# A change to a kernel

A Trainium2 kernel in raw Bass. Each change is traced through the code before it is run; then its result is given, and at the end why.

## The inputs

From the reference program:

~~~python
kernel_name = 'mk_metaformer_d1_conv_nchw512_r4_ecfa96'
~~~

The reference program's inputs, by name, type and shape:

~~~text
x: float32 [4, 128, 16, 16]
L0_conv_norm_g: float32 [128]
L0_conv_norm_b: float32 [128]
L0_conv_in_proj_w: float32 [128, 32]
L0_conv_conv_w: float32 [64, 4]
L0_conv_conv_b: float32 [64]
L0_conv_x_proj_w: float32 [34, 64]
L0_conv_dt_proj_w: float32 [64, 2]
L0_conv_dt_proj_b: float32 [64]
L0_conv_A_log: float32 [64, 16]
L0_conv_D_param: float32 [64]
L0_conv_out_proj_w: float32 [32, 64]
L0_conv_proj_w: float32 [128, 128]
L0_conv_proj_b: float32 [128]
L0_conv_skip_scale: float32 [1]
L0_ffn_router_w: float32 [16, 128]
L0_ffn_gate_w: float32 [16, 128, 256]
L0_ffn_up_w: float32 [16, 128, 256]
L0_ffn_down_w: float32 [16, 256, 128]
~~~

## The kernel

This version passes the check below.

~~~python
from contextlib import ExitStack
import numpy as np
import concourse.bass as bass
from concourse import mybir
P = 128
BATCH, C, T = 4, 128, 256
CHUNKS, DM, DI = 4, 32, 64
PAIRS = CHUNKS // 2
NS = 16
RANK = 2
TAPS = 4
E, F = 16, 256
FH = F // P
HALVES = 2
N = BATCH * T // HALVES
GROUPS = HALVES * PAIRS
DTK = 2 * RANK + 1
LN2 = float(np.log(2.0))
LOG1P = (2.00000001, 0.66666317, 0.40024839, 0.27961494, 0.28174741)
BLK = N // P
EPS_IN, EPS = 1e-6, 1e-5
WCH = 2
CHUNKS_W = 2 * E // WCH
SCAN0, SCAN1 = 0, PAIRS * NS
STEPS = GROUPS * NS
POOL0 = 3 * NS
POOL_SLOTS = 20
PIECES = 9
F32, F32R, U32 = mybir.dt.float32, mybir.dt.float32r, mybir.dt.uint32
ALU, ACT = mybir.AluOpType, mybir.ActivationFunctionType
COLS = {}
_at = 0
for _name, _width in (("norm_g", 1), ("norm_b", 1), ("proj_b", 1), ("skip", 1), ("conv_w", TAPS), ("conv_b", 1),
                      ("D", 1), ("A_log", NS), ("in_x", P), ("in_z", P), ("bc", P), ("dt_in", 2 * RANK),
                      ("dt_out", P), ("out", 2 * DM), ("proj", P), ("router", E)):
    COLS[_name] = (_at, _at + _width)
    _at += _width
NPACK = _at
def build(nc, x, params, gate_w, up_w, down_w, out):
    with ExitStack() as ctx:
        def sb(name, shape, dt=F32):
            return ctx.enter_context(nc.sbuf_tensor(name, shape, dt))
        bank = [ctx.enter_context(nc.psum_tensor(f"bank{i}", [P, N], F32)) for i in range(8)]
        DECAY = (0, 1)
        STATE_SUM = (7, 6, 7)
        BACK = ((4, 5, 6), (0, 1, 2))
        YSUM, SPREAD = 6, 7
        def b_bank(k):
            return (2, 5)[k % 2] if k < SCAN1 - 2 else 2
        def c_bank(k):
            return (3, 4)[k % 2] if k < SCAN1 - 2 else 3
        def gate_bank(k, f):
            return 0 if k >= E and f else 4
        def up_bank(k, f):
            return 1 if k >= E and f else 5
        X = sb("X", [P, HALVES, N])
        par = sb("par", [P, NPACK])
        W_hi = [sb("Wg_hi", [P, E, F], F32R), sb("Wu_hi", [P, E, F], F32R)]
        W_lo = [sb("Wg_lo", [P, E, F], F32R), sb("Wu_lo", [P, E, F], F32R)]
        Wd = sb("Wd", [P, E, FH, C])
        mean_w = sb("mean_w", [P, P])
        var_in_w = sb("var_in_w", [P, P])
        cst = sb("cst", [P, 4])
        ident = sb("ident", [P, P])
        iota_e = sb("iota_e", [P, BLK, E])
        sel = sb("sel", [P, NS, P], F32R)
        sel_e = sb("sel_e", [P // 2, E, P], F32R)
        A = sb("A", [P, NS])
        xm = sb("xm", [P, HALVES, N])
        sq = sb("sq", [P, HALVES, N])
        chk = sb("chk", [P, HALVES, N])
        xc = sb("xc", [P, GROUPS, N])
        zs = sb("zs", [P, GROUPS, N])
        dt = sb("dt", [P, GROUPS, N])
        dtx = sb("dtx", [P, GROUPS, N])
        BC = sb("BC", [P, GROUPS, N], F32R)
        y = sb("y", [P, GROUPS, N])
        ring = sb("ring", [P, 3 + 2 + 2 + 3, N])
        u, Bs, h, hc = ring[:, 0:3], ring[:, 3:5], ring[:, 5:7], ring[:, 7:10]
        L = sb("L", [P, BLK, E])
        top = sb("top", [P, BLK, 8])
        topi = sb("topi", [P, BLK, 8], U32)
        topf = sb("topf", [P, BLK, 2])
        w01 = sb("w01", [P, BLK, 2])
        e1 = sb("e1", [P, BLK, 1])
        oh = sb("oh", [P, 2, BLK, E])
        cpad = sb("cpad", [P, BLK, P // 2])
        CE = sb("CE", [P // 2, HALVES, N], F32R)
        tn_hi = sb("tn_hi", [P, HALVES, N], F32R)
        tn_lo = sb("tn_lo", [P, HALVES, N], F32R)
        xs_hi = sb("xs_hi", [P, 2, N], F32R)
        xs_lo = sb("xs_lo", [P, 2, N], F32R)
        xs = xc[:, 0, :]
        th = dt[:, 0:FH]
        hid = (y[:, 0:FH], zs[:, 0:FH])
        tn = xm
        dtr = ring[0:DTK, 5:5 + GROUPS]
        lr = ring[:, 0:GROUPS]
        lw = dtx
        sel_tmp = y[:].rearrange("p g n -> p (g n)")
        sel_e_tmp = dt[0:64].rearrange("p g n -> p (g n)")
        stage = (ring[:, 4], ring[:, 9])
        eps_in, eps, zero, mln2 = (cst[:, i:i + 1] for i in range(4))
        def p(name):
            a, b = COLS[name]
            return par[:, a:b]
        names = ("x_in0 x_in1 par_in wd_in const0 const1 ident_r sel0 sel1 sel_r sele_r A_r cen_r sq_r mean_r var_r ln_r "
                 "rstd_r norm_r chk_r xi_r z_r conv_r xc_r zs_r bc_r dtraw_r dtr_r dtp_r bch_r bcl_r abs_r lz_r lw_r "
                 "lq_r lp_r dt_r dtx_r pB pC Bs_r dA_r u_r scan_r hc_r red_r acc_r yg_r y_r op_r y2_r y3_r "
                 "pj_r x1_r tn_r tnh_r tnl_r lg_r L_r top_r topi_r topf_r dif_r ex_r sum_r w0_r w1_r eq_r ow_r ce_r "
                 "tr_r ceh_r cel_r ceb_r xs_r xsh_r xsl_r g_r up_r th_r m_r hid_r yd_r res_r out_d "
                 "w_hi w_lo").split() + [f"w_in{c}" for c in range(CHUNKS_W)]
        S = {n: ctx.enter_context(nc.semaphore(n)) for n in names}
        def acc_count(k):
            return sum(1 for i in range(POOL0, k) if i % NS)
        def beside(slot):
            steps = [i for i in range(POOL_SLOTS) if i % 5 != 4]
            if slot in steps:
                return POOL0 + steps.index(slot)
            return STEPS if slot == POOL_SLOTS else None
        def back_pieces(e):
            first = POOL_SLOTS // FH + 1
            i, room = e - first, E - first
            return range(PIECES * i // room, PIECES * (i + 1) // room) if i >= 0 else ()
        block = ctx.enter_context(nc.Block())
        @block.sync
        def _(sp):
            for hb in range(HALVES):
                sp.dma_start(X[:, hb, :].rearrange("p (b t) -> p b t", t=T),
                             x[2 * hb:2 * hb + 2].rearrange("b c t -> c b t")).then_inc(S[f"x_in{hb}"], 16)
            for c in range(CHUNKS_W):
                if c >= 2:
                    sp.wait_ge(S["w_lo"], c - 1)
                src = (gate_w, up_w)[c * WCH // E][c * WCH % E:c * WCH % E + WCH]
                sp.dma_start(stage[c % 2].rearrange("p (e f) -> p e f", f=F), src.rearrange("e h f -> h e f"))\
                    .then_inc(S[f"w_in{c}"], 16)
                if c == 3:
                    sp.dma_start(Wd[:], down_w.rearrange("e (f p) h -> p e f h", p=P)).then_inc(S["wd_in"], 16)
            for hb in range(HALVES):
                sp.wait_ge(S["res_r"], hb + 1)
                sp.dma_start(out[2 * hb:2 * hb + 2].rearrange("b c t -> c b t"),
                             X[:, hb, :].rearrange("p (b t) -> p b t", t=T)).then_inc(S["out_d"], 16)
            sp.wait_ge(S["out_d"], 16 * HALVES)
        @block.gpsimd
        def _(pool):
            g = nc.gpsimd
            g.memset(mean_w[:], 1.0 / C).then_inc(S["const0"], 1)
            g.memset(var_in_w[:], (1.0 + EPS) / C).then_inc(S["const0"], 1)
            for i, value in enumerate((EPS_IN * EPS, EPS, 0.0, -LN2)):
                g.memset(cst[:, i:i + 1], value).then_inc(S["const0"], 1)
            g.memset(sel_tmp, 0.0).then_inc(S["sel0"], 1)
            pool.wait_ge(S["sel0"], 1)
            for q in range(4):
                v = sel_tmp[32 * q:32 * q + 32, :].rearrange("r (s j d) -> r s j d", s=NS, j=2)
                g.affine_select(out=v, in_=v, compare_op=ALU.not_equal, fill=1.0, base=0,
                                pattern=[[-1, NS], [-NS, 2], [0, DI]], channel_multiplier=1).then_inc(S["sel1"], 1)
            pool.wait_ge(S["sel1"], 4)
            g.memset(dtr, 1.0).then_inc(S["const1"], 1)
            g.memset(cpad[:], 0.0).then_inc(S["const1"], 1)
            g.iota(iota_e[:], pattern=[[0, BLK], [1, E]], base=0, channel_multiplier=0,
                   allow_small_or_imprecise_dtypes=True).then_inc(S["const1"], 1)
            g.memset(ident[:], 0.0).then_inc(S["sel0"], 1)
            pool.wait_ge(S["sel0"], 2)
            g.affine_select(out=ident[:], in_=ident[:], compare_op=ALU.not_equal, fill=1.0, base=0,
                            pattern=[[-1, P]], channel_multiplier=1).then_inc(S["ident_r"], 1)
            g.memset(sel_e_tmp, 0.0).then_inc(S["sel0"], 1)
            pool.wait_ge(S["sel0"], 3)
            for part in range(2):
                v = sel_e_tmp[32 * part:32 * part + E, :].rearrange("r (e m) -> r e m", e=E)
                g.affine_select(out=v, in_=v, compare_op=ALU.not_equal, fill=0.5, base=0,
                                pattern=[[-1, E], [0, P]], channel_multiplier=1).then_inc(S["sel1"], 1)
            pool.wait_ge(S["sel1"], 6)
            def split_rest(c):
                pool.wait_ge(S["w_hi"], c + 1)
                w, es = c * WCH // E, slice(c * WCH % E, c * WCH % E + WCH)
                g.tensor_tensor(W_lo[w][:, es], stage[c % 2].rearrange("p (e f) -> p e f", f=F),
                                W_hi[w][:, es].bitcast(F32), ALU.subtract).then_inc(S["w_lo"], 1)
            for c in range(CHUNKS_W):
                split_rest(c)
            for gr in range(GROUPS):
                pool.wait_ge(S["dt_r"], gr + 1)
                g.tensor_tensor(dtx[:, gr, :], dt[:, gr, :], xc[:, gr, :], ALU.mult).then_inc(S["dtx_r"], 1)
            def scan_input(k):
                pool.wait_ge(S["Bs_r"], k + 1)
                if k >= 3:
                    pool.wait_ge(S["scan_r"], 2 * (k - 2))
                g.tensor_tensor(u[:, k % 3], dtx[:, k // NS, :], Bs[:, k % 2], ALU.mult).then_inc(S["u_r"], 1)
            def add_state(k):
                if k > POOL0:
                    pool.wait_ge(S["hc_r"], k + 1)
                    pool.wait_ge(S["acc_r"], acc_count(k))
                    g.tensor_tensor(y[:, k // NS, :], y[:, k // NS, :], hc[:, k % 3], ALU.add).then_inc(S["acc_r"], 1)
            def split_scaled(k):
                pool.wait_ge(S["xsh_r"], k + 1)
                if k >= 2:
                    pool.wait_ge(S["up_r"], FH * (k - 1))
                g.tensor_tensor(xs_lo[:, k % 2, :], xs, xs_hi[:, k % 2, :].bitcast(F32), ALU.subtract)\
                    .then_inc(S["xsl_r"], 1)
            pool.wait_ge(S["dtx_r"], GROUPS)
            for k in range(SCAN0, POOL0):
                scan_input(k)
            split_scaled(0)
            for slot in range(FH * E):
                k = beside(slot)
                if k is not None:
                    if k < STEPS:
                        scan_input(k)
                    add_state(k - 1)
                if slot % FH == 0 and slot // FH + 1 < E:
                    split_scaled(slot // FH + 1)
            for e in range(E):
                split_scaled(E + e)
        @block.scalar
        def _(act):
            a = nc.scalar
            act.dma_start(par[:], params).then_inc(S["par_in"], 16)
            a.preload_act_table_set("natural_log_exp_and_others")
            act.wait_ge(S["par_in"], 16)
            act.wait_ge(S["const0"], 6)
            a.activation(A[:], p("A_log"), ACT.Exp, bias=zero).then_inc(S["A_r"], 1)
            def square(hb, n):
                act.wait_ge(S["cen_r"], n + 1)
                a.activation(sq[:, hb, :], xm[:, hb, :], ACT.Square, bias=zero).then_inc(S["sq_r"], 1)
            def inverse_std(hb, n, b, bias):
                act.wait_ge(S["var_r"], n + 1)
                a.activation(sq[:, hb, :], bank[b][:], ACT.Ln, bias=bias).then_inc(S["ln_r"], 1)
                act.wait_ge(S["ln_r"], n + 1)
                a.activation(sq[:, hb, :], sq[:, hb, :], ACT.Exp, scale=-0.5, bias=zero).then_inc(S["rstd_r"], 1)
            def round_weights(c):
                act.wait_ge(S[f"w_in{c}"], 16)
                w, es = c * WCH // E, slice(c * WCH % E, c * WCH % E + WCH)
                a.activation(W_hi[w][:, es], stage[c % 2].rearrange("p (e f) -> p e f", f=F), ACT.Copy)\
                    .then_inc(S["w_hi"], 1)
            for hb in range(HALVES):
                square(hb, hb)
            for hb in range(HALVES):
                inverse_std(hb, hb, 2 + hb, eps_in)
            a.preload_act_table_set("silu_and_others")
            round_weights(0)
            round_weights(1)
            for gr in range(GROUPS):
                act.wait_ge(S["z_r"], gr + 1)
                a.activation(zs[:, gr, :], bank[gr][:], ACT.Silu, bias=zero).then_inc(S["zs_r"], 1)
            for gr in range(GROUPS):
                act.wait_ge(S["conv_r"], TAPS * GROUPS - GROUPS + gr + 1)
                a.activation(xc[:, gr, :], y[:, gr, :], ACT.Silu, bias=p("conv_b")).then_inc(S["xc_r"], 1)
            a.preload_act_table_set("sigmoid_and_others")
            for c in range(2, 8):
                round_weights(c)
            act.wait_ge(S["const1"], 3)
            for gr in range(GROUPS):
                act.wait_ge(S["dtraw_r"], gr + 1)
                a.activation(dtr[0:2 * RANK, gr, :], bank[gr][0:2 * RANK, :], ACT.Copy).then_inc(S["dtr_r"], 1)
                act.wait_ge(S["bc_r"], gr + 1)
                a.activation(BC[:, gr, :], bank[4 + gr][:], ACT.Copy).then_inc(S["bch_r"], 1)
            for gr in range(GROUPS):
                act.wait_ge(S["dtp_r"], gr + 1)
                act.wait_ge(S["sele_r"], 1)
                a.activation(dt[:, gr, :], bank[gr][:], ACT.Abs, bias=zero).then_inc(S["abs_r"], 1)
                act.wait_ge(S["abs_r"], gr + 1)
                a.activation(dt[:, gr, :], dt[:, gr, :], ACT.Sigmoid, scale=-1.0, bias=mln2).then_inc(S["lz_r"], 1)
                act.wait_ge(S["lz_r"], gr + 1)
                a.activation(lw[:, gr, :], dt[:, gr, :], ACT.Square, bias=zero).then_inc(S["lw_r"], 1)
            a.preload_act_table_set("natural_log_exp_and_others")
            for c in range(8, CHUNKS_W):
                round_weights(c)
            def copy_b(k):
                act.wait_ge(S["pB"], k + 1)
                if k >= 2:
                    act.wait_ge(S["u_r"], k - 1)
                a.activation(Bs[:, k % 2], bank[b_bank(k)][:], ACT.Copy).then_inc(S["Bs_r"], 1)
            def decay(k):
                if k >= 2:
                    act.wait_ge(S["scan_r"], 2 * (k - 1))
                s = k % NS
                a.activation(bank[DECAY[k % 2]][:], dt[:, k // NS, :], ACT.Exp, scale=A[:, s:s + 1], bias=zero)\
                    .then_inc(S["dA_r"], 1)
            def scan_step(k):
                decay(k)
                if k + 2 < STEPS:
                    copy_b(k + 2)
            act.wait_ge(S["A_r"], 2)
            act.wait_ge(S["dt_r"], GROUPS)
            act.wait_ge(S["w_lo"], CHUNKS_W)
            copy_b(0)
            copy_b(1)
            for k in range(SCAN0, SCAN1):
                scan_step(k)
            def back(hb, i):
                bk = BACK[hb]
                if i == 2:
                    square(hb, HALVES + 2 * hb)
                if i in (3, 6):
                    a.preload_act_table_set("natural_log_exp_and_others")
                if i == 3:
                    inverse_std(hb, HALVES + 2 * hb, bk[2], eps)
                if i == 5:
                    square(hb, HALVES + 2 * hb + 1)
                if i == 6:
                    inverse_std(hb, HALVES + 2 * hb + 1, bk[2], eps)
                    act.wait_ge(S["tn_r"], hb + 1)
                    a.activation(tn_hi[:, hb, :], tn[:, hb, :], ACT.Copy).then_inc(S["tnh_r"], 1)
                if i == 7:
                    act.wait_ge(S["dif_r"], hb + 1)
                    a.activation(e1[:], e1[:], ACT.Exp, bias=zero).then_inc(S["ex_r"], 1)
                if i == 8:
                    act.wait_ge(S["tr_r"], BLK * (hb + 1))
                    a.activation(CE[:, hb, :], bank[bk[1]][0:64, :], ACT.Copy).then_inc(S["ceh_r"], 1)
            def round_scaled(k):
                act.wait_ge(S["xs_r"], k + 1)
                if k >= 2:
                    act.wait_ge(S["up_r"], FH * (k - 1))
                a.activation(xs_hi[:, k % 2, :], xs, ACT.Copy).then_inc(S["xsh_r"], 1)
            def gate_tanh(k, f):
                act.wait_ge(S["g_r"], FH * k + f + 1)
                if k:
                    act.wait_ge(S["hid_r"], FH * (k - 1) + f + 1)
                a.activation(th[:, f, :], bank[gate_bank(k, f)][:], ACT.Tanh, scale=0.5, bias=zero).then_inc(S["th_r"], 1)
            for k in range(SCAN1, POOL0):
                scan_step(k)
                if k % 2:
                    back(0, (k - SCAN1) // 2)
            back(0, PIECES - 1)
            a.preload_act_table_set("exp_and_others")
            round_scaled(0)
            for k in range(HALVES * E):
                for f in range(FH):
                    gate_tanh(k, f)
                    j = beside(FH * k + f)
                    if j is not None and j < STEPS:
                        scan_step(j)
                    if f == 0 and k + 1 < HALVES * E and k != E - 1:
                        round_scaled(k + 1)
                if k < E:
                    for i in back_pieces(k):
                        back(1, i)
                if k == E - 1:
                    round_scaled(E)
        @block.vector
        def _(dve):
            v = nc.vector
            def centre(hb, n, b, src):
                dve.wait_ge(S["mean_r"], n + 1)
                v.tensor_tensor(xm[:, hb, :], src, bank[b][:], ALU.subtract).then_inc(S["cen_r"], 1)
            def scale(hb, n, name="norm_r"):
                dve.wait_ge(S["rstd_r"], n + 1)
                v.tensor_tensor(xm[:, hb, :], xm[:, hb, :], sq[:, hb, :], ALU.mult).then_inc(S[name], 1)
            for hb in range(HALVES):
                centre(hb, hb, hb, X[:, hb, :])
            dve.wait_ge(S["sel1"], 4)
            v.tensor_copy(sel[:].rearrange("p s m -> p (s m)"), sel_tmp).then_inc(S["sel_r"], 1)
            dve.wait_ge(S["A_r"], 1)
            v.tensor_scalar(A[:], A[:], -1.0, None, ALU.mult).then_inc(S["A_r"], 1)
            for hb in range(HALVES):
                scale(hb, hb)
            dve.wait_ge(S["par_in"], 16)
            for hb in range(HALVES):
                dve.wait_ge(S["norm_r"], hb + 1)
                v.tensor_scalar(chk[:, hb, :], xm[:, hb, :], p("norm_g"), p("norm_b"), ALU.mult, ALU.add)\
                    .then_inc(S["chk_r"], 1)
            dve.wait_ge(S["sel_r"], 1)
            cw = COLS["conv_w"][0]
            for tap in range(TAPS):
                for gr in range(GROUPS):
                    w = par[:, cw + TAPS - 1 - tap:cw + TAPS - tap]
                    src = bank[4 + gr][:].rearrange("p (b t) -> p b t", t=T)[:, :, 0:T - tap]
                    dst = y[:, gr, :].rearrange("p (b t) -> p b t", t=T)[:, :, tap:T]
                    if tap == 0:
                        dve.wait_ge(S["xi_r"], gr + 1)
                        v.tensor_scalar(dst, src, w, None, ALU.mult).then_inc(S["conv_r"], 1)
                    else:
                        dve.wait_ge(S["conv_r"], (tap - 1) * GROUPS + gr + 1)
                        v.scalar_tensor_tensor(dst, src, w, dst, ALU.mult, ALU.add).then_inc(S["conv_r"], 1)
            dve.wait_ge(S["sel1"], 6)
            v.tensor_copy(sel_e[:].rearrange("p e m -> p (e m)"), sel_e_tmp).then_inc(S["sele_r"], 1)
            for gr in range(GROUPS):
                dve.wait_ge(S["bch_r"], gr + 1)
                for r in (slice(32, 64), slice(96, 128)):
                    v.tensor_tensor(BC[r, gr, :], bank[4 + gr][r, :], BC[r, gr, :].bitcast(F32), ALU.subtract)\
                        .then_inc(S["bcl_r"], 1)
            for gr in range(GROUPS):
                dve.wait_ge(S["lw_r"], gr + 1)
                v.tensor_scalar(lr[:, gr, :], lw[:, gr, :], LOG1P[4], LOG1P[3], ALU.mult, ALU.add).then_inc(S["lq_r"], 1)
            for i in (None, 2, 1):
                for gr in range(GROUPS):
                    dve.wait_ge(S["lq_r"], (0 if i is None else 3 - i) * GROUPS + gr + 1)
                    v.scalar_tensor_tensor(lr[:, gr, :], lr[:, gr, :], 0.0 if i is None else LOG1P[i], lw[:, gr, :],
                                           ALU.add, ALU.mult).then_inc(S["lq_r"], 1)
            for gr in range(GROUPS):
                dve.wait_ge(S["lq_r"], 3 * GROUPS + gr + 1)
                v.scalar_tensor_tensor(lr[:, gr, :], lr[:, gr, :], LOG1P[0], dt[:, gr, :], ALU.add, ALU.mult)\
                    .then_inc(S["lp_r"], 1)
            for gr in range(GROUPS):
                dve.wait_ge(S["lp_r"], gr + 1)
                v.scalar_tensor_tensor(dt[:, gr, :], bank[gr][:], 0.0, lr[:, gr, :], ALU.max, ALU.add)\
                    .then_inc(S["dt_r"], 1)
            def scan(k):
                dve.wait_ge(S["dA_r"], k + 1)
                dve.wait_ge(S["u_r"], k + 1)
                if k >= 2:
                    dve.wait_ge(S["hc_r"], k - 1)
                for b in range(2):
                    t = slice(b * T, (b + 1) * T)
                    v.tensor_tensor_scan(h[:, k % 2, t], bank[DECAY[k % 2]][:, t], u[:, k % 3, t], 0.0,
                                         ALU.mult, ALU.add).then_inc(S["scan_r"], 1)
            def weigh(k):
                dve.wait_ge(S["pC"], k + 1)
                dve.wait_ge(S["scan_r"], 2 * (k + 1))
                if k >= 3:
                    dve.wait_ge(S["red_r"], min(k - 2, POOL0))
                if k - 3 > POOL0:
                    dve.wait_ge(S["acc_r"], acc_count(k - 2))
                dst = y[:, k // NS, :] if k == POOL0 else hc[:, k % 3]
                v.tensor_tensor(dst, h[:, k % 2], bank[c_bank(k)][:], ALU.mult).then_inc(S["hc_r"], 1)
            def finish_group(gr):
                if gr < GROUPS - 1:
                    dve.wait_ge(S["red_r"], NS * (gr + 1))
                    total = bank[STATE_SUM[gr]][:]
                else:
                    dve.wait_ge(S["acc_r"], acc_count(STEPS))
                    total = y[:, gr, :]
                v.scalar_tensor_tensor(y[:, gr, :], xc[:, gr, :], p("D"), total, ALU.mult, ALU.add)\
                    .then_inc(S["yg_r"], 1)
                dve.wait_ge(S["yg_r"], gr + 1)
                v.tensor_tensor(y[:, gr, :], y[:, gr, :], zs[:, gr, :], ALU.mult).then_inc(S["y_r"], 1)
            def back(hb, i):
                bk = BACK[hb]
                if i == 0:
                    finish_group(PAIRS * hb + 1)
                if i == 1:
                    dve.wait_ge(S["op_r"], hb + 1)
                    v.scalar_tensor_tensor(chk[:, hb, :], chk[:, hb, :], p("skip"), bank[bk[0]][:], ALU.mult, ALU.add)\
                        .then_inc(S["y2_r"], 1)
                if i == 2:
                    centre(hb, HALVES + 2 * hb, bk[1], chk[:, hb, :])
                if i == 3:
                    scale(hb, HALVES + 2 * hb)
                    dve.wait_ge(S["norm_r"], HALVES + hb + 1)
                    v.tensor_scalar(chk[:, hb, :], xm[:, hb, :], p("norm_g"), p("norm_b"), ALU.mult, ALU.add)\
                        .then_inc(S["y3_r"], 1)
                if i == 4:
                    dve.wait_ge(S["pj_r"], hb + 1)
                    v.scalar_tensor_tensor(X[:, hb, :], bank[bk[0]][:], p("proj_b"), X[:, hb, :], ALU.add, ALU.add)\
                        .then_inc(S["x1_r"], 1)
                if i == 5:
                    centre(hb, HALVES + 2 * hb + 1, bk[1], X[:, hb, :])
                if i == 6:
                    scale(hb, HALVES + 2 * hb + 1, "tn_r")
                    dve.wait_ge(S["tnh_r"], hb + 1)
                    v.tensor_tensor(tn_lo[:, hb, :], tn[:, hb, :], tn_hi[:, hb, :].bitcast(F32), ALU.subtract)\
                        .then_inc(S["tnl_r"], 1)
                if i == 7:
                    dve.wait_ge(S["lg_r"], hb + 1)
                    v.tensor_copy(L[:].rearrange("p b e -> p (b e)"), bank[bk[0]][:, 0:BLK * E]).then_inc(S["L_r"], 1)
                    dve.wait_ge(S["L_r"], hb + 1)
                    for b in range(BLK):
                        v.max(top[:, b, :], L[:, b, :]).then_inc(S["top_r"], 1)
                    for b in range(BLK):
                        dve.wait_ge(S["top_r"], BLK * hb + b + 1)
                        v.max_index(topi[:, b, :], top[:, b, :], L[:, b, :]).then_inc(S["topi_r"], 1)
                    v.tensor_tensor(e1[:], top[:, :, 1:2], top[:, :, 0:1], ALU.subtract).then_inc(S["dif_r"], 1)
                    dve.wait_ge(S["topi_r"], BLK * (hb + 1))
                    v.tensor_copy(topf[:], topi[:, :, 0:2]).then_inc(S["topf_r"], 1)
                if i == 8:
                    dve.wait_ge(S["topf_r"], hb + 1)
                    for j in range(2):
                        v.tensor_tensor(oh[:, j], iota_e[:], topf[:, :, j:j + 1].broadcast_to([P, BLK, E]),
                                        ALU.is_equal).then_inc(S["eq_r"], 1)
                    dve.wait_ge(S["ex_r"], hb + 1)
                    v.tensor_scalar(w01[:, :, 0:1], e1[:], 1.0, None, ALU.add).then_inc(S["sum_r"], 1)
                    dve.wait_ge(S["sum_r"], hb + 1)
                    v.reciprocal(w01[:, :, 0:1], w01[:, :, 0:1]).then_inc(S["w0_r"], 1)
                    dve.wait_ge(S["w0_r"], hb + 1)
                    v.tensor_tensor(w01[:, :, 1:2], e1[:], w01[:, :, 0:1], ALU.mult).then_inc(S["w1_r"], 1)
                    dve.wait_ge(S["w1_r"], hb + 1)
                    for j in range(2):
                        dve.wait_ge(S["eq_r"], 2 * hb + j + 1)
                        v.tensor_tensor(oh[:, j], oh[:, j], w01[:, :, j:j + 1].broadcast_to([P, BLK, E]), ALU.mult)\
                            .then_inc(S["ow_r"], 1)
                    dve.wait_ge(S["ow_r"], 2 * hb + 2)
                    for part in range(2):
                        v.tensor_tensor(cpad[:, :, 32 * part:32 * part + E], oh[:, 0], oh[:, 1], ALU.add)\
                            .then_inc(S["ce_r"], 1)
                    dve.wait_ge(S["ceh_r"], hb + 1)
                    v.tensor_tensor(CE[32:64, hb, :], bank[bk[1]][32:64, :], CE[32:64, hb, :].bitcast(F32),
                                    ALU.subtract).then_inc(S["cel_r"], 1)
            def scale_tokens(k):
                dve.wait_ge(S["ceb_r"], k + 1)
                if k:
                    dve.wait_ge(S["xsl_r"], k)
                v.tensor_tensor(xs, tn[:, k // E, :], bank[SPREAD][:], ALU.mult).then_inc(S["xs_r"], 1)
            def gate(k, f):
                dve.wait_ge(S["th_r"], FH * k + f + 1)
                v.scalar_tensor_tensor(th[:, f, :], th[:, f, :], 1.0, bank[gate_bank(k, f)][:], ALU.add, ALU.mult)\
                    .then_inc(S["m_r"], 1)
            def hidden(k, f):
                dve.wait_ge(S["up_r"], FH * k + f + 1)
                dve.wait_ge(S["m_r"], FH * k + f + 1)
                if k >= 2:
                    dve.wait_ge(S["yd_r"], FH * (k - 2) + f + 1)
                v.tensor_tensor(hid[k % 2][:, f, :], th[:, f, :], bank[up_bank(k, f)][:], ALU.mult).then_inc(S["hid_r"], 1)
            for k in range(SCAN0, SCAN1):
                scan(k)
                if k:
                    weigh(k - 1)
                if k == NS + 3:
                    finish_group(0)
            for k in range(SCAN1, POOL0):
                scan(k)
                weigh(k - 1)
                if k % 2:
                    back(0, (k - SCAN1) // 2)
            weigh(POOL0 - 1)
            back(0, PIECES - 1)
            finish_group(2)
            scale_tokens(0)
            for k in range(HALVES * E):
                for f in range(FH):
                    gate(k, f)
                    j = beside(FH * k + f)
                    if j is not None and j < STEPS:
                        scan(j)
                    hidden(k, f)
                    if j is not None and j > POOL0:
                        weigh(j - 1)
                    if f == 0 and k + 1 < HALVES * E and k != E - 1:
                        scale_tokens(k + 1)
                if k < E:
                    for i in back_pieces(k):
                        back(1, i)
                if k % E == E - 1:
                    if k == E - 1:
                        scale_tokens(E)
                    hb = k // E
                    dve.wait_ge(S["yd_r"], (k + 1) * FH)
                    v.tensor_tensor(X[:, hb, :], X[:, hb, :], bank[YSUM][:], ALU.add).then_inc(S["res_r"], 1)
        @block.tensor
        def _(pe):
            t = nc.tensor
            pe.wait_ge(S["const0"], 2)
            def mm(o, w, r, name, start=True, stop=True):
                return t.matmul(o, w, r, start=start, stop=stop).then_inc(S[name], 1)
            def mean(b, src):
                mm(bank[b][:], mean_w[:], src, "mean_r")
            def variance(hb, n, b, w):
                pe.wait_ge(S["sq_r"], n + 1)
                mm(bank[b][:], w[:], sq[:, hb, :], "var_r")
            for hb in range(HALVES):
                pe.wait_ge(S[f"x_in{hb}"], 16)
                mean(hb, X[:, hb, :])
            for hb in range(HALVES):
                variance(hb, hb, 2 + hb, var_in_w)
            pe.wait_ge(S["par_in"], 16)
            for hb in range(HALVES):
                pe.wait_ge(S["chk_r"], hb + 1)
                for q in range(PAIRS):
                    rows = slice(64 * q, 64 * q + 64)
                    mm(bank[4 + 2 * hb + q][:], p("in_x")[rows], chk[rows, hb, :], "xi_r")
            pe.wait_ge(S["cen_r"], HALVES)
            pe.wait_ge(S["ln_r"], HALVES)
            for hb in range(HALVES):
                for q in range(PAIRS):
                    rows = slice(64 * q, 64 * q + 64)
                    mm(bank[2 * hb + q][:], p("in_z")[rows], chk[rows, hb, :], "z_r")
            for gr in range(GROUPS):
                pe.wait_ge(S["xc_r"], gr + 1)
                pe.wait_ge(S["zs_r"], gr + 1)
                mm(bank[gr][0:2 * RANK, :], p("dt_in"), xc[:, gr, :], "dtraw_r")
                mm(bank[4 + gr][:], p("bc"), xc[:, gr, :], "bc_r")
            for gr in range(GROUPS):
                pe.wait_ge(S["dtr_r"], gr + 1)
                mm(bank[gr][:], p("dt_out")[0:DTK], dtr[:, gr, :], "dtp_r")
            pe.wait_ge(S["sel_r"], 1)
            pe.wait_ge(S["ident_r"], 1)
            pe.wait_ge(S["bcl_r"], 2 * GROUPS)
            pe.wait_ge(S["dt_r"], GROUPS)
            def sum_state(k):
                gr, s = divmod(k, NS)
                if k == 2 * NS:
                    pe.wait_ge(S["yg_r"], 2)
                elif s == 0 and gr:
                    pe.wait_ge(S["hc_r"], k)
                pe.wait_ge(S["hc_r"], k + 1)
                mm(bank[STATE_SUM[gr]][:], ident[:], hc[:, k % 3], "red_r", s == 0, s == NS - 1)
            def spread_b(k):
                used = k if b_bank(k) == b_bank(k - 1) else k - 1
                if used > 0:
                    pe.wait_ge(S["Bs_r"], used)
                mm(bank[b_bank(k)][:], sel[0:64, k % NS, :], BC[0:64, k // NS, :], "pB")
            def spread_c(k):
                used = k if c_bank(k) == c_bank(k - 1) else k - 1
                if used > 0:
                    pe.wait_ge(S["hc_r"], used)
                mm(bank[c_bank(k)][:], sel[64:128, k % NS, :], BC[64:128, k // NS, :], "pC")
            spread_b(0)
            spread_c(0)
            spread_b(1)
            for k in range(SCAN0, SCAN1):
                spread_b(k + 2)
                if k + 1 < SCAN1 - 2:
                    spread_c(k + 1)
                if k >= 2:
                    sum_state(k - 2)
                if k >= SCAN1 - 2:
                    spread_c(k)
            def back(hb, i):
                bk = BACK[hb]
                if i == 1:
                    for q in range(PAIRS):
                        pe.wait_ge(S["y_r"], 2 * hb + q + 1)
                        o = t.matmul(bank[bk[0]][64 * q:64 * q + 64, :], p("out"), y[:, 2 * hb + q, :],
                                     start=True, stop=True)
                    o.then_inc(S["op_r"], 1)
                if i == 2:
                    pe.wait_ge(S["y2_r"], hb + 1)
                    mean(bk[1], chk[:, hb, :])
                if i == 3:
                    variance(hb, HALVES + 2 * hb, bk[2], mean_w)
                if i == 4:
                    pe.wait_ge(S["y3_r"], hb + 1)
                    mm(bank[bk[0]][:], p("proj"), chk[:, hb, :], "pj_r")
                if i == 5:
                    pe.wait_ge(S["x1_r"], hb + 1)
                    mean(bk[1], X[:, hb, :])
                if i == 6:
                    variance(hb, HALVES + 2 * hb + 1, bk[2], mean_w)
                if i == 7:
                    pe.wait_ge(S["tn_r"], hb + 1)
                    for b in range(BLK):
                        o = t.matmul(bank[bk[0]][:, b * E:(b + 1) * E], tn[:, hb, b * P:(b + 1) * P], p("router"),
                                     start=True, stop=True)
                    o.then_inc(S["lg_r"], 1)
                if i == 8:
                    pe.wait_ge(S["ce_r"], 2 * (hb + 1))
                    for b in range(BLK):
                        t.transpose(bank[bk[1]][0:64, b * P:(b + 1) * P], cpad[:, b, :], ident[:])\
                            .then_inc(S["tr_r"], 1)
            def spread_gate(k):
                pe.wait_ge(S["cel_r"], k // E + 1)
                if k:
                    pe.wait_ge(S["xs_r"], k)
                mm(bank[SPREAD][:], sel_e[:, k % E, :], CE[:, k // E, :], "ceb_r")
            def product(b, w, k, f, hi, lo, name):
                ws = slice(f * P, (f + 1) * P)
                t.matmul(bank[b][:], W_hi[w][:, k % E, ws], hi, start=True, stop=False)
                t.matmul(bank[b][:], W_hi[w][:, k % E, ws], lo, start=False, stop=False)
                mm(bank[b][:], W_lo[w][:, k % E, ws], hi, name, False, True)
            def down(k, f):
                pe.wait_ge(S["hid_r"], FH * k + f + 1)
                e = k % E
                if e == 0 and f == 0 and k:
                    pe.wait_ge(S["res_r"], k // E)
                mm(bank[YSUM][:], Wd[:, e, f, :], hid[k % 2][:, f, :], "yd_r",
                   e == 0 and f == 0, e == E - 1 and f == FH - 1)
            for k in range(SCAN1, POOL0):
                spread_b(k + 2)
                sum_state(k - 2)
                spread_c(k)
                if k % 2:
                    back(0, (k - SCAN1) // 2)
            sum_state(POOL0 - 2)
            sum_state(POOL0 - 1)
            back(0, PIECES - 1)
            pe.wait_ge(S["sele_r"], 1)
            pe.wait_ge(S["wd_in"], 16)
            pe.wait_ge(S["w_lo"], CHUNKS_W)
            pe.wait_ge(S["yg_r"], 3)
            spread_gate(0)
            for k in range(HALVES * E):
                hb = k // E
                if k == E:
                    pe.wait_ge(S["cel_r"], HALVES)
                for f in range(FH):
                    slot = FH * k + f
                    if f == 0:
                        pe.wait_ge(S["tnl_r"], hb + 1)
                    if slot:
                        pe.wait_ge(S["m_r"], slot if gate_bank(k, f) == gate_bank((slot - 1) // FH, 1 - f) else slot - 1)
                    product(gate_bank(k, f), 0, k, f, tn_hi[:, hb, :], tn_lo[:, hb, :], "g_r")
                    j = beside(slot)
                    if j is not None:
                        if j + 2 < STEPS:
                            spread_b(j + 2)
                        if j > POOL0:
                            spread_c(j - 1)
                    if f == 0:
                        pe.wait_ge(S["xsl_r"], k + 1)
                    if slot:
                        pe.wait_ge(S["hid_r"], slot if up_bank(k, f) == up_bank((slot - 1) // FH, 1 - f) else slot - 1)
                    product(up_bank(k, f), 1, k, f, xs_hi[:, k % 2, :], xs_lo[:, k % 2, :], "up_r")
                    if f == 0 and k + 1 < HALVES * E and k != E - 1:
                        spread_gate(k + 1)
                    if k % E:
                        down(k - 1, f)
                if k < E:
                    for i in back_pieces(k):
                        back(1, i)
                if k % E == E - 1:
                    if k == E - 1:
                        spread_gate(E)
                    for f in range(FH):
                        down(k, f)
def kernel(**inputs):
    import concourse.bacc as bacc
    from concourse.bass_utils import run_bass_kernel_spmd as run
    a = {k.removeprefix("L0_"): np.asarray(v) for k, v in inputs.items()}
    par = np.zeros((P, NPACK), np.float32)
    def put(name, m, row=0, col=0):
        c0 = COLS[name][0] + col
        par[row:row + m.shape[0], c0:c0 + m.shape[1]] = m
    put("norm_g", a["conv_norm_g"][:, None])
    put("norm_b", a["conv_norm_b"][:, None])
    put("proj_b", a["conv_proj_b"][:, None])
    put("skip", np.broadcast_to(a["conv_skip_scale"][:, None], (P, 1)))
    put("proj", a["conv_proj_w"].T)
    put("router", a["ffn_router_w"].T)
    for j in range(2):
        for name, key in (("conv_b", "conv_conv_b"), ("D", "conv_D_param")):
            put(name, a[key][:, None], DI * j)
        put("conv_w", a["conv_conv_w"], DI * j)
        put("A_log", a["conv_A_log"], DI * j)
        put("dt_in", a["conv_x_proj_w"].T[:, 0:RANK], DI * j, RANK * j)
        put("dt_out", a["conv_dt_proj_w"].T, RANK * j, DI * j)
        put("dt_out", a["conv_dt_proj_b"][None, :], 2 * RANK, DI * j)
        put("out", a["conv_out_proj_w"].T, DI * j, DM * j)
        for part in range(2):
            for i in range(2):
                put("bc", a["conv_x_proj_w"].T[:, RANK + NS * i:RANK + NS * (i + 1)], DI * j, 64 * i + 32 * part + NS * j)
    for q in range(CHUNKS):
        put("in_x", a["conv_in_proj_w"].T[:, 0:DI], DM * q, DI * (q % 2))
        put("in_z", a["conv_in_proj_w"].T[:, DI:2 * DI], DM * q, DI * (q % 2))
    arrays = {"x": np.ascontiguousarray(a["x"].reshape(BATCH, C, T)), "params": par, "gate_w": a["ffn_gate_w"],
              "up_w": a["ffn_up_w"], "down_w": a["ffn_down_w"]}
    nc = bacc.Bacc("TRN2", target_bir_lowering=False, num_devices=1)
    args = [nc.dram_tensor(k, v.shape, F32, kind="ExternalInput").ap() for k, v in arrays.items()]
    out = nc.dram_tensor("out", (BATCH, C, T), F32, kind="ExternalOutput").ap()
    build(nc, *args, out)
    r = run(nc, [arrays], core_ids=[0])
    return r.results[0]["out"].reshape(BATCH, C, 16, 16)
~~~

## The check

Each version is built for the chip and then run in the instruction-level simulator with its race detector on. The run must end, and the outputs must be finite and agree with the reference within bounds. A version can fail by a data race, a semaphore race, a deadlock, NaN or inf, wrong values, a read of memory that it has not written, or a refusal by the build. The simulator fills memory that was never written with NaN and refuses most reads of bytes that still belong to an earlier tile. The race detector takes semaphore waits and drains, with what follows from them, as order. Queue order serves between TensorE's matmuls and transposes, except in the row-tile case below; on another engine it does not order a compute instruction's write after an earlier compute instruction's read, whatever the distance. It also counts as data races, when nothing orders them, two engines on one PSUM bank and 32-partition quadrant, reads included; two matmuls from different row tiles of one tiling mode into one bank and quadrant; and two Pool instructions in which different Q7 cores both read or both write the same 16 partitions, the cores being counted from each operand's start partition. A wait on an engine's compute instruction covers its earlier compute instructions. Most reads of SBUF or PSUM bytes last written under another tensor's name are refused, padding included.

## Change 1, to the kernel above

~~~diff
--- before.py
+++ after.py
@@ -25,6 +25,7 @@
 STEPS = GROUPS * NS
 POOL0 = 3 * NS
 POOL_SLOTS = 20
+FRONT_W = 8
 PIECES = 9
 F32, F32R, U32 = mybir.dt.float32, mybir.dt.float32r, mybir.dt.uint32
 ALU, ACT = mybir.AluOpType, mybir.ActivationFunctionType
@@ -45,10 +46,11 @@
         STATE_SUM = (7, 6, 7)
         BACK = ((4, 5, 6), (0, 1, 2))
         YSUM, SPREAD = 6, 7
-        def b_bank(k):
-            return (2, 5)[k % 2] if k < SCAN1 - 2 else 2
+        B_BANK = 2
         def c_bank(k):
-            return (3, 4)[k % 2] if k < SCAN1 - 2 else 3
+            return 3 + k % 3 if k < SCAN1 else 3
+        def c_before(k):
+            return max((j + 1 for j in range(k) if c_bank(j) == c_bank(k)), default=0)
         def gate_bank(k, f):
             return 0 if k >= E and f else 4
         def up_bank(k, f):
@@ -99,7 +101,7 @@
         lw = dtx
         sel_tmp = y[:].rearrange("p g n -> p (g n)")
         sel_e_tmp = dt[0:64].rearrange("p g n -> p (g n)")
-        stage = (ring[:, 4], ring[:, 9])
+        stage = (sq[:, 0], sq[:, 1])
         eps_in, eps, zero, mln2 = (cst[:, i:i + 1] for i in range(4))
         def p(name):
             a, b = COLS[name]
@@ -131,6 +133,8 @@
             for c in range(CHUNKS_W):
                 if c >= 2:
                     sp.wait_ge(S["w_lo"], c - 1)
+                else:
+                    sp.wait_ge(S["norm_r"], c + 1)
                 src = (gate_w, up_w)[c * WCH // E][c * WCH % E:c * WCH % E + WCH]
                 sp.dma_start(stage[c % 2].rearrange("p (e f) -> p e f", f=F), src.rearrange("e h f -> h e f"))\
                     .then_inc(S[f"w_in{c}"], 16)
@@ -175,7 +179,7 @@
                 w, es = c * WCH // E, slice(c * WCH % E, c * WCH % E + WCH)
                 g.tensor_tensor(W_lo[w][:, es], stage[c % 2].rearrange("p (e f) -> p e f", f=F),
                                 W_hi[w][:, es].bitcast(F32), ALU.subtract).then_inc(S["w_lo"], 1)
-            for c in range(CHUNKS_W):
+            for c in range(FRONT_W):
                 split_rest(c)
             for gr in range(GROUPS):
                 pool.wait_ge(S["dt_r"], gr + 1)
@@ -199,6 +203,8 @@
             pool.wait_ge(S["dtx_r"], GROUPS)
             for k in range(SCAN0, POOL0):
                 scan_input(k)
+                if k % 2 and FRONT_W + k // 2 < CHUNKS_W:
+                    split_rest(FRONT_W + k // 2)
             split_scaled(0)
             for slot in range(FH * E):
                 k = beside(slot)
@@ -236,8 +242,6 @@
             for hb in range(HALVES):
                 inverse_std(hb, hb, 2 + hb, eps_in)
             a.preload_act_table_set("silu_and_others")
-            round_weights(0)
-            round_weights(1)
             for gr in range(GROUPS):
                 act.wait_ge(S["z_r"], gr + 1)
                 a.activation(zs[:, gr, :], bank[gr][:], ACT.Silu, bias=zero).then_inc(S["zs_r"], 1)
@@ -245,8 +249,6 @@
                 act.wait_ge(S["conv_r"], TAPS * GROUPS - GROUPS + gr + 1)
                 a.activation(xc[:, gr, :], y[:, gr, :], ACT.Silu, bias=p("conv_b")).then_inc(S["xc_r"], 1)
             a.preload_act_table_set("sigmoid_and_others")
-            for c in range(2, 8):
-                round_weights(c)
             act.wait_ge(S["const1"], 3)
             for gr in range(GROUPS):
                 act.wait_ge(S["dtraw_r"], gr + 1)
@@ -254,6 +256,8 @@
                 act.wait_ge(S["bc_r"], gr + 1)
                 a.activation(BC[:, gr, :], bank[4 + gr][:], ACT.Copy).then_inc(S["bch_r"], 1)
             for gr in range(GROUPS):
+                for c in range(gr * FRONT_W // GROUPS, (gr + 1) * FRONT_W // GROUPS):
+                    round_weights(c)
                 act.wait_ge(S["dtp_r"], gr + 1)
                 act.wait_ge(S["sele_r"], 1)
                 a.activation(dt[:, gr, :], bank[gr][:], ACT.Abs, bias=zero).then_inc(S["abs_r"], 1)
@@ -262,13 +266,11 @@
                 act.wait_ge(S["lz_r"], gr + 1)
                 a.activation(lw[:, gr, :], dt[:, gr, :], ACT.Square, bias=zero).then_inc(S["lw_r"], 1)
             a.preload_act_table_set("natural_log_exp_and_others")
-            for c in range(8, CHUNKS_W):
-                round_weights(c)
             def copy_b(k):
                 act.wait_ge(S["pB"], k + 1)
                 if k >= 2:
                     act.wait_ge(S["u_r"], k - 1)
-                a.activation(Bs[:, k % 2], bank[b_bank(k)][:], ACT.Copy).then_inc(S["Bs_r"], 1)
+                a.activation(Bs[:, k % 2], bank[B_BANK][:], ACT.Copy).then_inc(S["Bs_r"], 1)
             def decay(k):
                 if k >= 2:
                     act.wait_ge(S["scan_r"], 2 * (k - 1))
@@ -276,16 +278,20 @@
                 a.activation(bank[DECAY[k % 2]][:], dt[:, k // NS, :], ACT.Exp, scale=A[:, s:s + 1], bias=zero)\
                     .then_inc(S["dA_r"], 1)
             def scan_step(k):
-                decay(k)
+                if k + 3 < STEPS:
+                    copy_b(k + 3)
                 if k + 2 < STEPS:
-                    copy_b(k + 2)
+                    decay(k + 2)
             act.wait_ge(S["A_r"], 2)
             act.wait_ge(S["dt_r"], GROUPS)
-            act.wait_ge(S["w_lo"], CHUNKS_W)
-            copy_b(0)
-            copy_b(1)
+            for k in range(3):
+                copy_b(k)
+            for k in range(2):
+                decay(k)
             for k in range(SCAN0, SCAN1):
                 scan_step(k)
+                if k % 2 and FRONT_W + k // 2 < CHUNKS_W:
+                    round_weights(FRONT_W + k // 2)
             def back(hb, i):
                 bk = BACK[hb]
                 if i == 2:
@@ -583,26 +589,23 @@
                 pe.wait_ge(S["hc_r"], k + 1)
                 mm(bank[STATE_SUM[gr]][:], ident[:], hc[:, k % 3], "red_r", s == 0, s == NS - 1)
             def spread_b(k):
-                used = k if b_bank(k) == b_bank(k - 1) else k - 1
-                if used > 0:
-                    pe.wait_ge(S["Bs_r"], used)
-                mm(bank[b_bank(k)][:], sel[0:64, k % NS, :], BC[0:64, k // NS, :], "pB")
+                if k:
+                    pe.wait_ge(S["Bs_r"], k)
+                mm(bank[B_BANK][:], sel[0:64, k % NS, :], BC[0:64, k // NS, :], "pB")
             def spread_c(k):
-                used = k if c_bank(k) == c_bank(k - 1) else k - 1
-                if used > 0:
-                    pe.wait_ge(S["hc_r"], used)
+                if c_before(k):
+                    pe.wait_ge(S["hc_r"], c_before(k))
                 mm(bank[c_bank(k)][:], sel[64:128, k % NS, :], BC[64:128, k // NS, :], "pC")
-            spread_b(0)
-            spread_c(0)
-            spread_b(1)
+            for k in range(3):
+                spread_b(k)
+            for k in range(2):
+                spread_c(k)
             for k in range(SCAN0, SCAN1):
-                spread_b(k + 2)
-                if k + 1 < SCAN1 - 2:
-                    spread_c(k + 1)
+                spread_b(k + 3)
+                if k + 2 < SCAN1:
+                    spread_c(k + 2)
                 if k >= 2:
                     sum_state(k - 2)
-                if k >= SCAN1 - 2:
-                    spread_c(k)
             def back(hb, i):
                 bk = BACK[hb]
                 if i == 1:
@@ -653,7 +656,7 @@
                 mm(bank[YSUM][:], Wd[:, e, f, :], hid[k % 2][:, f, :], "yd_r",
                    e == 0 and f == 0, e == E - 1 and f == FH - 1)
             for k in range(SCAN1, POOL0):
-                spread_b(k + 2)
+                spread_b(k + 3)
                 sum_state(k - 2)
                 spread_c(k)
                 if k % 2:
@@ -679,8 +682,8 @@
                     product(gate_bank(k, f), 0, k, f, tn_hi[:, hb, :], tn_lo[:, hb, :], "g_r")
                     j = beside(slot)
                     if j is not None:
-                        if j + 2 < STEPS:
-                            spread_b(j + 2)
+                        if j + 3 < STEPS:
+                            spread_b(j + 3)
                         if j > POOL0:
                             spread_c(j - 1)
                     if f == 0:
~~~

### Trace

1. The diff, hunk by hunk.
 - `FRONT_W = 8` is a new constant.
 - `B_BANK = 2` replaces the pair (2, 5). `c_bank` cycles banks 3, 4, 5 for k < 32, then stays on 3. `c_before` is new.
 - `stage` moves from `ring[:, 4]`, `ring[:, 9]` to `sq[:, 0]`, `sq[:, 1]`.
 - SP adds `norm_r` waits for chunks 0 and 1.
 - Pool runs `split_rest` for 8 chunks up front, then one chunk after each odd `scan_input` until chunk 15.
 - Act moves `round_weights(0..7)` into the dt loop, two per group. Chunks 8..15 come after odd scan steps.
 - `scan_step(k)` becomes `copy_b(k+3)` then `decay(k+2)`. The prologue is three copies and two decays. The wait on `w_lo` 16 is gone.
 - PE runs B three ahead and C two ahead, with new waits on `Bs_r` and `hc_r`.

2. Stage in `sq`. The DMA of chunk c (0 or 1) waits `norm_r` c+1. That increment is `scale(c, c)`, the DVE read of `sq[:, c]`, which waits `rstd_r`. Behind `rstd_r` stand `ln_r` and `var_r`, so the PE read and Act's accesses are finished. Later chunks wait `w_lo` c-1, which is the Pool read of chunk c-2. That split itself waited for `w_hi`, so Act's read is covered too. A chunk is 2 x 256 = 512 floats, exactly one `sq` half.

3. Can the later `square(0, 2)` overwrite staged weights now that the `w_lo` wait has left Act? It sits in back piece 2, at k = 37, after `copy_b(40)`, which waits `u_r` 39. `scan_input(38)` lies after `split_rest(15)` on Pool, so that wait would cover the split.

4. Bank 2. `spread_b(k)` waits `Bs_r` k, meaning the copy of k-1 has been read out. `copy_b(k)` waits `pB` k+1. The earlier users of bank 2 end at `dt_r` 4, which PE waits for. No overlap here.

5. Banks 3, 4, 5. `c_before(3)` = 1, so PE waits `hc_r` 1, DVE's read of step 0. `c_before(31)` = 29 (bank 4, last used by 28). `c_before(32)` = 31 (bank 3, last used by 30). Before the scan, banks 4 and 5 end at `bcl_r` 8 and bank 3 ends at `dt_r` 4, both waited for. Back piece 1 writes bank 4 behind PE's wait for `hc_r` 32 in `sum_state(31)`, hence after `weigh(31)`.

6. Decay banks 0 and 1. `decay(k+2)` waits `scan_r` 2(k+1), so both halves of scan k have read the bank. The prologue writes banks 0 and 1 after `dt_r` 4. This is ordered.

7. Front chunks. Act at gr = 0 rounds 0 and 1, which need `w_in0` and `w_in1`. At gr = 1 it rounds 2 and 3, which need `w_lo` 1 and 2. Pool reaches `split_rest(0)` after `sel1` 6, and that needs nothing from the dt loop. The front finishes with `w_hi` = 8 and `w_lo` = 8, and Pool goes on to `dtx`.

8. First scan trips by hand. Pool runs `scan_input(0)` (needs `Bs_r` 1) and `scan_input(1)` (needs `Bs_r` 2), leaving `u_r` = 2. At k = 1 the condition `k % 2 and FRONT_W + k // 2 < CHUNKS_W` holds with 8 < 16, so `split_rest(8)` comes next. Its first line is `pool.wait_ge(S["w_hi"], c + 1)`, a wait for 9. `scan_input(2)` stands behind it.

9. Act's side. `copy_b(0)` and `copy_b(1)` have no `u_r` wait. `copy_b(2)` waits `u_r` 1. `decay(0)` and `decay(1)` follow. At k = 0, `copy_b(3)` waits `u_r` 2, which is met, and `decay(2)` waits `scan_r` 2, which scan(0) supplies. At k = 1, `scan_step(1)` begins with `copy_b(4)`, whose line `act.wait_ge(S["u_r"], k - 1)` asks for `u_r` 3. Only after this step does Act reach `round_weights(8)`.

10. Is there another source for either count? `u_r` is incremented only in `scan_input`, and its third increment is `scan_input(2)`, queued behind Pool's wait for `w_hi` 9. `w_hi` is incremented only in `round_weights`. Eight calls precede the scan, and the ninth stands behind Act's wait for `u_r` 3. Pool waits for Act and Act waits for Pool, each for an instruction queued behind its own wait. The cycle is closed and does not depend on timing.

11. Could the old prefetch distance hide it? With `copy_b(k + 2)` the step k = 1 would ask for only `u_r` 2. The new `k + 3` asks for one more than Pool has issued before its split, so the distance together with the new interleave makes the cycle.

12. PE and DVE at the stop. PE `spread_b(4)` waits `Bs_r` 4, which `copy_b(3)` gives. `spread_b(5)` waits `Bs_r` 5, which never comes. DVE finishes scan(1) and `weigh(0)`, then scan(2) waits `u_r` 3. Neither engine can raise `u_r` or `w_hi`.

13. Weighing. The moved stage, the shared B bank and the rotating C banks are all ordered up to the stop, and the new operands keep full-partition fp32 shapes on engines that may touch them. The certain fault is the Act–Pool cycle at k = 1, on every schedule. The forecast is a deadlock in the first scan steps.

Verdict before the run: it deadlocks (chance of passing: 2 in 100).

### Result

The version deadlocked.

~~~text
DeadlockException: Deadlock detected!
simulate(): machine quiescent with 45 timeline(s) still parked — deadlock:
  core 0 I-1386: parked on SemWait { wait: SyncWait { sync_type: semaphore, id: 142, ant_name: Some("u_r"), wait_mode: sem_ge_imm, wait_value: Some(3), wait_reg: None }, receive_overhead_ns: 11 }
  core 0 I-162: parked on SemWait { wait: SyncWait { sync_type: semaphore, id: 185, ant_name: Some("w_hi"), wait_mode: sem_ge_imm, wait_value: Some(9), wait_reg: None }, receive_overhead_ns: 35 }
  core 0 I-2624: parked on SemWait { wait: SyncWait { sync_type: semaphore, id: 140, ant_name: Some("Bs_r"), wait_mode: sem_ge_imm, wait_value: Some(5), wait_reg: None }, receive_overhead_ns: 29 }
[cut]
~~~

## Trying a fix

Steps 8 to 10 found it: Act waits for `u_r` 3, Pool for `w_hi` 9; PE's `Bs_r` 5 follows. The message is cut. Three-ahead copies need three `Bs` slots. Steps 47 and 48 repeat the slip through `split_scaled`, so moving one split would not suffice.

~~~diff
--- before.py
+++ after.py
@@ -79,5 +79,6 @@
         y = sb("y", [P, GROUPS, N])
         ring = sb("ring", [P, 3 + 2 + 2 + 3, N])
-        u, Bs, h, hc = ring[:, 0:3], ring[:, 3:5], ring[:, 5:7], ring[:, 7:10]
+        u, h, hc = ring[:, 0:3], ring[:, 5:7], ring[:, 7:10]
+        Bs = (ring[:, 3], ring[:, 4], xm[:, 1])
         L = sb("L", [P, BLK, E])
         top = sb("top", [P, BLK, 8])
@@ -189,5 +190,5 @@
                 if k >= 3:
                     pool.wait_ge(S["scan_r"], 2 * (k - 2))
-                g.tensor_tensor(u[:, k % 3], dtx[:, k // NS, :], Bs[:, k % 2], ALU.mult).then_inc(S["u_r"], 1)
+                g.tensor_tensor(u[:, k % 3], dtx[:, k // NS, :], Bs[k % 3], ALU.mult).then_inc(S["u_r"], 1)
             def add_state(k):
                 if k > POOL0:
@@ -269,7 +270,7 @@
             def copy_b(k):
                 act.wait_ge(S["pB"], k + 1)
-                if k >= 2:
-                    act.wait_ge(S["u_r"], k - 1)
-                a.activation(Bs[:, k % 2], bank[B_BANK][:], ACT.Copy).then_inc(S["Bs_r"], 1)
+                if k >= 3:
+                    act.wait_ge(S["u_r"], k - 2)
+                a.activation(Bs[k % 3], bank[B_BANK][:], ACT.Copy).then_inc(S["Bs_r"], 1)
             def decay(k):
                 if k >= 2:
~~~

`copy_b(k + 3)` now waits for `u_r` k + 1, which `scan_input(k)` gives before any split, at steps 1, 47 and 48 alike. A larger ring would strain SBUF, so `xm[:, 1]` serves: `dt_r` 4 covers its old readers, and `centre` in back piece 2 of half 1 rewrites it after `scan(62)` waited for `u_r` 63. `square(0, 2)` still follows the last split. The remaining risk is a hidden ordering fault in the mixed phase. Chance of passing: 88 in 100.

The patched version passed the check.

The run confirms that no wait stays stuck and no race is found; the patched version was not run on a chip. It cures the fault, keeping the prefetch and the interleaving, but ties up `xm[:, 1]` during the scan. "Three-ahead copies need three `Bs` slots" is too strong: two serve if Pool multiplies one step further before it blocks. "before any split" holds only for the split queued next: at step 47 all sixteen weight splits stand earlier.

## Why change 1 failed

A wait is met only if the call that supplies its count is not queued behind something that needs the waiting engine to move on; this comes from the code, where neither count has another source. Before the change all weight splits preceded the scan, and `copy_b(k + 2)` asked only for `u_r` k + 1. A chip would hang too (not run): the Trainium skill's page on debugging hangs names unsatisfiable semaphore waits as a cause.

The trace in hindsight. Steps 8 to 10 hold and decided it. Step 12's starved `spread_b(5)` agrees with the message, and step 11's contrast with the old distance recounts correctly: at k = 1 the old call is `copy_b(3)`, which asks for `u_r` 2. The trace ended at the first stop and so did not reach a later cycle, between `copy_b(50)` and `split_scaled(0)`, which no run showed alone. The deadlock itself did not settle the ordering of the stage and the C banks in steps 2, 3 and 5; those lines stand unchanged in the patched version, which passed. There, step 3's `copy_b(40)` waits for `u_r` 38, still after `split_rest(15)`.

To carry over. When a change deepens a prefetch or interleaves other work between engines' queues, list for each wait the call that supplies its count and check that this call does not sit behind a wait that, directly or through other engines, can be met only after the first wait has passed. Repeat the check at every phase boundary, such as the move from the scan loop to the slot loop.
